# A change to a kernel

A Trainium2 kernel in Tile for eight cores. Each change is traced through the code before it is run; then its result is given, and at the end why.

## The inputs

From the reference program:

~~~python
kernel_name = 'mk_macaron_d1_jaxref_r8_261d13'
~~~

The reference program's inputs, by name, type and shape, before any split over the cores:

~~~text
L0_attn_resid: bfloat16 [4, 1024, 128]
L0_attn_W_Q: bfloat16 [128, 16, 64]
L0_attn_W_K: bfloat16 [128, 16, 64]
L0_attn_W_V: bfloat16 [128, 16, 64]
L0_attn_W_out: bfloat16 [64, 16, 128]
L0_attn_b_out: bfloat16 [128]
L0_ffn_wqkv: bfloat16 [2, 128, 1536]
L0_ffn_q_scale: bfloat16 [2, 64]
L0_ffn_k_scale: bfloat16 [2, 64]
L0_ffn_wo: bfloat16 [2, 512, 128]
L0_ffn_ln_g: bfloat16 [2, 128]
L0_ffn_ln_b: bfloat16 [2, 128]
L0_ffn_w1: bfloat16 [2, 128, 682]
L0_ffn_b1: bfloat16 [2, 682]
L0_ffn_w2: bfloat16 [2, 341, 128]
L0_ffn_b2: bfloat16 [2, 128]
~~~

## The kernel

This version passes the check below. Parts that the changes do not touch are left out, as marked.

~~~python
import math
import numpy as np
import ml_dtypes
import concourse.bass as bass
import concourse.tile as tile
from concourse import mybir
from concourse.replica_groups import get_cc_xor_peer_info
from concourse.libnrt import (
    get_dma_mask_from_physical,
    logical_to_physical_core_id,
    CoreAddress,
)
BF = mybir.dt.bfloat16
F32 = mybir.dt.float32
AF = mybir.ActivationFunctionType
OP = mybir.AluOpType
ET = mybir.EngineType
T = 580
OFF = 444
HEADS = 8
CHUNKS = [(0, 324), (324, 256)]
TILES = [(0, 68, 0, 68)] + [(4 + 64 * (m - 1), 128, 4 + 64 * m, 64) for m in range(1, 9)]
BLOCKS = [(0, 68)] + [(68 + 128 * i, 128) for i in range(4)]
SHIFT = 20.0
SUM_LO, SUM_HI = 1e-32, 1e32
HT = [(0, 128), (128, 128), (256, 85)]
def input_shard_spec():
    return {}
def _tables():
    half = np.arange(0, 64, 2, dtype=np.float64)
    inv = 1.0 / 10000.0 ** (half / 64)
    t = np.arange(T, dtype=np.float64)
    fr = t[None, :] * inv[:, None]
    base = (half + 0.4 * 64) / (1.4 * 64)
    power = (t - 288) / 32.0
    sc = base[:, None] ** power[None, :]
    c, s = np.cos(fr), np.sin(fr)
    tab = np.stack([c * sc, s * sc, c / sc, s / sc], 0)
    tab = np.tile(tab[:, None], (1, 4, 1, 1)).reshape(4, 128, T)
    return np.ascontiguousarray(tab.transpose(1, 0, 2)).astype(np.float32)
def _fallback(tc, ins, out):
    nc = tc.nc
    I32 = mybir.dt.int32
    V = nc.vector
    AX = mybir.AxisListType.X
    resid = ins["L0_attn_resid"]
    with tc.tile_pool(name="fbc", bufs=1) as cp, tc.tile_pool(name="fbw", bufs=2) as wk, tc.tile_pool(
        name="fbp", bufs=2, space=bass.MemoryType.PSUM
    ) as ps:
# ... lines 50 to 64 left out
        fcs = cp.tile([128, fcat.shape[1]], BF, name="fb_c")
        nc.sync.dma_start(out=fcs[:], in_=fd[:, :])
        IDN, BAND, TRI, FILL = fcs[:, 0:128], fcs[:, 128:384], fcs[:, 384:512], fcs[:, 512:640]
        TAB = fcs[:, 640:1664].rearrange("p (a t d) -> p a t d", a=4, t=8)
        def load(shape, src, name, np_=128):
            tl = cp.tile(shape, BF, name=name)
            nc.sync.dma_start(out=tl[0:np_], in_=src)
            return tl
        wqkv = load([128, 2, 1536], ins["L0_ffn_wqkv"][:, :, :].rearrange("l d n -> d l n"), "f_wqkv")
        w1 = load([128, 2, 682], ins["L0_ffn_w1"][:, :, :].rearrange("l d n -> d l n"), "f_w1")
        wo = cp.tile([128, 2, 4, 128], BF, name="f_wo")
        w2 = cp.tile([128, 2, 3, 128], BF, name="f_w2")
        for l in range(2):
            nc.sync.dma_start(
                out=wo[:, l], in_=ins["L0_ffn_wo"][l, :, :].rearrange("(c p) n -> p c n", p=128)
            )
            nc.sync.dma_start(
# ... lines 82 to 85 left out
        wat = cp.tile([128, 3, 1024], BF, name="f_wat")
        for i, nm in enumerate(("L0_attn_W_Q", "L0_attn_W_K", "L0_attn_W_V")):
            nc.sync.dma_start(out=wat[:, i, :], in_=ins[nm][:, :, :].rearrange("d h k -> d (h k)"))
        wout = cp.tile([128, 8, 128], BF, name="f_wout")
# ... lines 90 to 94 left out
        def row(src, n, name):
            tl = cp.tile([128, n], BF, name=name)
            nc.sync.dma_start(out=tl[:], in_=src.to_broadcast([128, n]))
            return tl
# ... lines 99 to 107 left out
        def p1():
            return ps.tile([128, 512], F32, name="f_p1", tag="f_p1", bufs=4)
        def trans(dst, src, ks):
            pt = p1()[:].bitcast(BF)
            for i, (o, w) in enumerate(ks):
                nc.tensor.transpose(pt[0:w, i * 128 : i * 128 + 128], src[:, o : o + w], IDN)
            for i, (o, w) in enumerate(ks):
                V.tensor_copy(dst[0:w, i, :], pt[0:w, i * 128 : i * 128 + 128])
        def small(n=1):
            return wk.tile([128, n], F32, name=f"f_s{n}", bufs=8)
        def ln(dst, src):
# ... lines 119 to 121 left out
            xc = wk.tile([128, 128], F32, name="f_xc")
            V.tensor_scalar(xc[:], src, m[:], None, OP.add)
            sq = wk.tile([128, 128], F32, name="f_sq")
# ... lines 125 to 131 left out
        def softmax_pv(s, n, vsrc, dst):
# ... lines 133 to 135 left out
            e = wk.tile([128, 1024], BF, name="f_e")
# ... lines 137 to 140 left out
            eT = wk.tile([128, 8, 128], BF, name="f_eT")
            nb = n // 128
            trans(eT, e, [(128 * k, 128) for k in range(nb)])
            z = p1()
            for k in range(nb):
                nc.tensor.matmul(
                    z[:, 0:64], lhsT=eT[:, k, :], rhs=vsrc(k), start=k == 0, stop=k == nb - 1
                )
            V.tensor_scalar(dst, z[:, 0:64], r[:], None, OP.mult)
        def shifted(X):
            S = wk.tile([128, 1032], BF, name="f_S", bufs=1)
            V.memset(S[64:128, 0:1], 0.0)
            for ti in range(8):
                xb = wk.tile([128, 128], BF, name="f_xb")
                V.tensor_copy(xb[:], X[:, ti, :])
                pt = p1()[:].bitcast(BF)
                nc.tensor.transpose(pt[:, 0:128], xb[:], IDN)
                V.tensor_copy(S[0:64, ti * 128 : ti * 128 + 128], pt[0:64, 0:128])
                V.tensor_copy(S[64:128, ti * 128 + 1 : ti * 128 + 129], pt[64:128, 0:128])
            return S
        def layer(X, l):
            S = shifted(X)
            qT = [wk.tile([128, 4, 1024], BF, name=f"f_qT{i}", bufs=1) for i in range(2)]
            v = wk.tile([128, 8, 512], BF, name="f_v", bufs=1)
            for ti in range(8):
                tk = slice(ti * 128, ti * 128 + 128)
                for i in range(3):
# ... lines 168 to 174 left out
                    a = wk.tile([128, 512], F32, name="f_a")
                    b = wk.tile([128, 512], F32, name="f_b")
# ... lines 177 to 189 left out
                    o = wk.tile([128, 512], BF, name="f_o")
# ... lines 191 to 198 left out
            for tq in range(8):
                o = wk.tile([128, 512], BF, name="f_ao")
                k0 = max(tq - 1, 0)
                n = (tq + 1 - k0) * 128
                for h in range(8):
# ... lines 204 to 212 left out
                    s = wk.tile([128, 1024], F32, name="f_sc")
# ... lines 214 to 217 left out
                oT = wk.tile([128, 4, 128], BF, name="f_oT")
                trans(oT, o, [(128 * k, 128) for k in range(4)])
                pt = p1()
                for k in range(4):
                    nc.tensor.matmul(
                        pt[:, 0:128], lhsT=oT[:, k, :], rhs=wo[:, l, k, :], start=k == 0, stop=k == 3
                    )
                V.tensor_tensor(X[:, tq, :], X[:, tq, :], pt[:, 0:128], OP.add)
            S = shifted(X)
            for ti in range(8):
                pt = p1()[:].bitcast(BF)
                nc.tensor.transpose(pt[:, 0:128], S[:, ti * 128 : ti * 128 + 128], IDN)
                hs = wk.tile([128, 128], F32, name="f_hs")
                V.tensor_copy(hs[:], pt[:, 0:128])
                ln(hs[:], hs[:])
                V.tensor_tensor(hs[:], hs[:], lg[l][:], OP.mult)
                hb = wk.tile([128, 128], BF, name="f_hb")
                V.tensor_tensor(hb[:], hs[:], lb[l][:], OP.add)
                hT = wk.tile([128, 1, 128], BF, name="f_hT")
                trans(hT, hb, [(0, 128)])
                ag = []
                for part in range(2):
# ... lines 240 to 247 left out
                    a = wk.tile([128, 341], F32, name=f"f_g{part}")
# ... lines 249 to 251 left out
                gg = wk.tile([128, 341], BF, name="f_gg")
                V.tensor_tensor(gg[:], ag[0][:], ag[1][:], OP.mult)
                gT = wk.tile([128, 3, 128], BF, name="f_gT")
# ... lines 255 to 262 left out
        def ffn(R):
            X = wk.tile([128, 8, 128], F32, name="f_X", bufs=1)
            for ti in range(8):
                ln(X[:, ti, :], R[:, ti, :])
            for l in range(2):
                layer(X, l)
            V.scalar_tensor_tensor(R[:], X[:], 0.5, R[:], OP.mult, OP.add)
        def causal(R):
            xT = wk.tile([128, 8, 128], BF, name="f_xT", bufs=1)
            for ti in range(8):
                xb = wk.tile([128, 128], BF, name="f_xb")
# ... lines 274 to 276 left out
            O = wk.tile([128, 8, 1024], BF, name="f_O", bufs=1)
            v = wk.tile([128, 8, 1024], BF, name="f_cv", bufs=1)
# ... lines 279 to 289 left out
            for j in range(8):
                qk = [wk.tile([128, 1024], BF, name=f"f_cq{i}", bufs=1) for i in range(2)]
# ... lines 292 to 302 left out
                for hh in range(2):
                    h = 2 * j + hh
                    r = slice(64 * hh, 64 * hh + 64)
                    for tq in range(8):
                        n = (tq + 1) * 128
                        s = wk.tile([128, 1024], F32, name="f_sc")
# ... lines 309 to 327 left out
            for tq in range(8):
                oT = wk.tile([128, 8, 128], BF, name="f_eT")
# ... lines 330 to 339 left out
        with tc.For_i(0, 4, 1) as b:
            xb = wk.tile([128, 8, 128], BF, name="f_x", bufs=1)
            nc.sync.dma_start(out=xb[:], in_=rf[bass.ds(b, 1)].squeeze(0))
            R = wk.tile([128, 8, 128], F32, name="f_R", bufs=1)
# ... lines 344 to 347 left out
            yo = wk.tile([128, 8, 128], BF, name="f_y", bufs=1)
            V.tensor_copy(yo[:], R[:])
            nc.sync.dma_start(out=of[bass.ds(b, 1)].squeeze(0), in_=yo[:])
def kernel(tc, ins, outs):
    nc = tc.nc
    A = lambda n: ins[n]
# ... lines 354 to 356 left out
    with ExitStack() as st:
        cp = st.enter_context(tc.tile_pool(name="const", bufs=1))
        wk = st.enter_context(tc.tile_pool(name="work", bufs=2))
        ps = st.enter_context(tc.tile_pool(name="psum", bufs=1, space=bass.MemoryType.PSUM))
        TSET = {AF.Ln: "natural_log_exp_and_others", AF.Exp: "natural_log_exp_and_others",
                AF.Gelu: "gelu_and_others"}
        tstate = {"set": None, "pre": None, "users": []}
        def nosync(inst, to, why):
            tc.add_manual_dep(
                inst.ins,
                to.ins.name,
                mybir.DependencyInfo(
                    mybir.DependencyClass.NoSync, mybir.DependencyReason.DATA
                ),
                reason=why,
            )
# ... lines 373 to 390 left out
        def const_np(eng, arr, name):
            d = nc.inline_tensor(arr.astype(ml_dtypes.bfloat16), name=name)
            t = cp.tile(list(arr.shape), BF, name=name + "_sb")
            eng.dma_start(out=t[:], in_=d[tuple(slice(None) for _ in arr.shape)])
            return t
# ... lines 396 to 416 left out
        sqk = cp.tile([8, 128], BF, name="sqk")
# ... lines 418 to 424 left out
        wqkv = cp.tile([128, 2, 1536], BF, name="wqkv")
        nc.scalar.dma_start(out=wqkv[:, 0, :], in_=A("L0_ffn_wqkv")[0, :, :])
        xt = cp.tile([128, 5, 128], BF, name="xt")
# ... lines 428 to 434 left out
        tabs = cp.tile([128, 4, T], BF, name="tabs")
        nc.sync.dma_start(out=tabs[:], in_=tabd[:, :, :])
        cb_ = const_np(nc.sync, cb, "masks")
        vec = cp.tile([128, 128], BF, name="vec")
        nc.vector.memset(vec[:], 0.0)
        w1 = cp.tile([128, 2, 682], BF, name="w1")
        nc.sync.dma_start(out=w1[:], in_=A("L0_ffn_w1")[:, :, :].rearrange("l d n -> d l n"))
        wo = cp.tile([128, 2, 4, 128], BF, name="wo")
        nc.sync.dma_start(
            out=wo[:], in_=A("L0_ffn_wo")[:, :, :].rearrange("l (c p) n -> p l c n", p=128)
        )
        nc.sync.dma_start(out=vec[0:2, :], in_=A("L0_ffn_ln_g")[:, :])
# ... lines 447 to 456 left out
        w2 = cp.tile([128, 2, 3, 128], BF, name="w2")
# ... lines 458 to 466 left out
        wat = cp.tile([128, 3, 512], BF, name="wat")
# ... lines 468 to 473 left out
        wout = cp.tile([128, 4, 128], BF, name="wout")
# ... lines 475 to 482 left out
        IDN = cc_[:, 0:128]
        CEN = cc_[:, 128:256]
        ONE = cc_[:, 256:384]
        BLK = cc_[:, 384:512]
        TRI = cb_[:, 0:128]
        MKL = cb_[:, 128:640].rearrange("p (r c) -> p r c", r=4)
        MKR = cb_[:, 640:1168].rearrange("p (r c) -> p r c", r=4)
        fc = cp.tile([128, 3], F32, name="fc")
# ... lines 491 to 493 left out
        IHALF = cp.tile([128, 128], BF, name="ihalf")
        def one(tag, name="ps"):
            return ps.tile([128, 512], F32, name=name, tag=tag, bufs=2)
        def sc2(name="sc"):
            return ps.tile([128, 2, 512], F32, name=name, tag="sc", bufs=2)
        def hot(pt, lhsT, rhs, n=128):
            m = lhsT.shape[-1]
            nc.tensor.matmul(
                pt[0:m, 512 - n : 512], lhsT=lhsT, rhs=rhs[:, 0:n], start=False, stop=True,
                skip_group_check=True,
            )
# ... lines 505 to 510 left out
        scol = cp.tile([128, 8], F32, name="scol")
        nc.vector.tensor_copy(scol[:], svt[:, 0:8])
        wqk = cp.tile([128, 2, 2, 2, 2, 4, 32], BF, name="wqk")
        tb = cp.tile([128, 2, 2, 2, 2, T], BF, name="tb")
# ... lines 515 to 543 left out
        col = cp.tile([128, 32], F32, name="col")
        lbb = cp.tile([128, 2], BF, name="lbb")
        LG = lambda l: col[:, l : l + 1]
        B2 = lambda l: col[:, 4 + l : 5 + l]
        BOUT = col[:, 6:7]
        def B1C(l, part, i):
            r = 16 + 2 * l + part if i == 2 else 8 + (l * 2 + part) * 2 + i
            return col[0 : HT[i][1], r : r + 1]
        w1f = cp.tile([128, 2, 682], BF, name="w1f")
        b1c = cp.tile([128, 2, 6], F32, name="b1c")
        w2h = cp.tile([128, 3, 128], BF, name="w2h")
        b2h = cp.tile([128, 1], F32, name="b2h")
        b2row = cp.tile([128, 128], F32, name="b2row")
        b2m = cp.tile([128, 128], BF, name="b2m")
        def late_setup():
            vtb = one("mm")[:].bitcast(BF)
            nc.tensor.transpose(vtb[:, 0:128], vec[:], IDN)
            nc.vector.tensor_copy(col[:], vtb[:, 0:32])
            nc.vector.tensor_copy(lbb[:], vtb[:, 2:4])
            nc.vector.tensor_scalar_mul(IHALF[:], IDN, 0.5)
            for l in range(2):
                nc.vector.tensor_scalar_mul(w1f[:, l, :], w1[:, l, :], LG(l))
                pb = one("mm")
                for part in range(2):
                    for i, (o, n) in enumerate(HT):
                        c = part * 3 + i
                        nc.tensor.matmul(
                            pb[0:n, c : c + 1],
                            lhsT=w1[:, l, part * 341 + o : part * 341 + o + n],
                            rhs=lbb[:, l : l + 1],
                            start=True,
                            stop=True,
                        )
                for part in range(2):
                    for i, (o, n) in enumerate(HT):
                        c = part * 3 + i
                        nc.vector.tensor_tensor(
                            b1c[0:n, l, c : c + 1],
                            pb[0:n, c : c + 1],
                            B1C(l, part, i),
                            OP.add,
                        )
            nc.vector.tensor_scalar_mul(w2h[:, 0:2, :], w2[:, 1, 0:2, :], 0.5)
            nc.vector.tensor_scalar_mul(w2h[0:85, 2, :], w2[0:85, 1, 2, :], 0.5)
            nc.vector.tensor_scalar_mul(b2h[:], B2(1), 0.5)
            nc.vector.tensor_copy(b2m[:], B2(1).to_broadcast([128, 128]))
            pt = one("mm")
            nc.tensor.matmul(pt[:, 0:128], lhsT=b2m[:], rhs=IHALF[:], start=True, stop=True)
            nc.vector.tensor_copy(b2row[:], pt[:, 0:128])
            layer_tables(1)
        vb = [cp.tile([128, 10, 8, 65], BF, name=f"vb{i}") for i in range(2)]
        for v in vb:
            nc.gpsimd.memset(v[:, :, :, 64:65], 1.0)
        NREC = 32
        recs = cp.tile([128, NREC, 8], F32, name="recs")
        nc.gpsimd.memset(recs[:], 1.0)
        recn = [0]
        def ln_T(src, dst, n):
            pt = one("mm")
            nc.tensor.matmul(pt[:, :n], lhsT=CEN, rhs=src, start=True, stop=True)
            hot(pt, CEN, src)
            sq = wk.tile([128, 512], BF, name="lnsq")
            actf(sq[:, :n], pt[:, :n], AF.Square)
            pv = one("mm")
            nc.tensor.matmul(pv[:, :n], lhsT=ONE, rhs=sq[:, :n], start=True, stop=True)
            hot(pv, ONE, sq)
            rs = wk.tile([128, 512], F32, name="lnlv")
            actf(rs[:, :n], pv[:, :n], AF.Ln, bias=fc[:, 0:1])
            actf(rs[:, :n], rs[:, :n], AF.Exp, scale=-0.5)
            nc.vector.tensor_tensor(dst, pt[:, :n], rs[:, :n], OP.mult)
        def skew(S, X, c0, n):
            nc.vector.tensor_copy(S[0:64, c0 : c0 + n], X[0:64, c0 : c0 + n])
            nc.vector.tensor_copy(S[64:128, c0 + 1 : c0 + 1 + n], X[64:128, c0 : c0 + n])
        def newS(name):
            S = wk.tile([128, T + 2], BF, name=name, bufs=2)
            nc.vector.memset(S[64:128, 0:1], 0.0)
            return S
        def qkv_chunk(l, S, ci, rot):
            v = vb[l]
            c0, n = CHUNKS[ci]
            cs = slice(c0, c0 + n)
            raw = wk.tile([128, 2, 2, 2, 324], BF, name="raw", tag="raw", bufs=2)
            sq = wk.tile([128, 2, 2, 2, 324], BF, name="sq", tag="sq", bufs=1)
            for qk in range(2):
                lnb = wk.tile([128, 2, 324], F32, name="lnb", bufs=2)
                rn = wk.tile([128, 2, 324], BF, name="rn", bufs=2)
                for g in range(2):
                    for half in range(2):
                        pt = one("qa")
                        nc.tensor.matmul(
                            pt[:, :n],
                            lhsT=wqk[:, l, qk, g, half, :, :].rearrange("p h d -> p (h d)"),
                            rhs=S[:, cs],
                            start=True,
                            stop=True,
                        )
                        hot(pt, wqk[:, l, qk, g, half, :, :].rearrange("p h d -> p (h d)"), S[:, cs])
                        actf(sq[:, qk, g, half, :n], pt[:, :n], AF.Square)
                        actf(raw[:, qk, g, half, :n], pt[:, :n], AF.Copy)
                for g in range(2):
                    pt = one("qa")
                    for half in range(2):
                        nc.tensor.matmul(
                            pt[:, :n],
                            lhsT=BLK,
                            rhs=sq[:, qk, g, half, :n],
                            start=half == 0,
                            stop=half == 1,
                        )
                    hot(pt, BLK, sq[:, qk, g, 0, :])
                    actf(lnb[:, g, :n], pt[:, :n], AF.Ln, scale=float(2**17))
                actf(rn[:, :, :n], lnb[:, :, :n], AF.Exp, scale=-0.5, bias=fc[:, 1:2])
                nc.vector.tensor_scalar_min(rn[:, :, :n], rn[:, :, :n], 1e12)
                for g in range(2):
                    R = rot[:, qk, g, :, cs]
                    uu = wk.tile([128, 2, 324], BF, name="u", bufs=4)
                    nc.vector.tensor_tensor(
                        uu[:, :, :n], raw[:, qk, g, ::-1, :n], tb[:, l, qk, 1, :, cs], OP.mult
                    )
                    nc.vector.tensor_tensor(
                        R, raw[:, qk, g, :, :n], tb[:, l, qk, 0, :, cs], OP.mult
                    )
                    nc.gpsimd.tensor_tensor(R, R, uu[:, :, :n], OP.add)
                    nc.vector.tensor_tensor(
                        R,
                        R,
                        rn[:, g, :n].unsqueeze(1).to_broadcast([128, 2, n]),
                        OP.mult,
                    )
            for m in (0, 2, 4) if ci == 0 else (6, 8):
                k0, nk, q0, nq = TILES[m]
                pt = one("qa")
                nc.tensor.matmul(
                    pt[0:nk, :],
                    lhsT=S[:, k0 : k0 + nk],
                    rhs=wqkv[:, l, 1024:1536],
                    start=True,
                    stop=True,
                )
                src = pt[0:nk, :].rearrange("p (h d) -> p h d", h=8)
                if m in (2, 6):
                    actf(v[0:nk, m, :, 0:64], src, AF.Copy)
                else:
                    nc.vector.tensor_copy(v[0:nk, m, :, 0:64], src)
            if ci == 0:
                nc.sync.dma_start(out=v[0:64, 1], in_=v[4:68, 0])
                nc.sync.dma_start(out=v[64:128, 1:5:2], in_=v[0:64, 2:6:2])
                nc.sync.dma_start(out=v[0:64, 3], in_=v[64:128, 2])
            else:
                nc.sync.dma_start(out=v[0:64, 5:9:2], in_=v[64:128, 4:8:2])
                nc.sync.dma_start(out=v[64:128, 5:9:2], in_=v[0:64, 6:10:2])
        def win_chunk(l, X, ci, rot, X2, S2):
            v = vb[l]
            c0, n = CHUNKS[ci]
            cs = slice(c0, c0 + n)
            tl = [m for m in range(9) if c0 <= TILES[m][2] < c0 + n]
            w0 = 68 if ci == 0 else 0
            pbs = []
            for g in range(2):
                scs = [sc2("sc") for _ in range(2)]
                for rr in range(4):
                    for h in range(4):
                        nc.tensor.matmul(
                            scs[h // 2][:, h % 2, w0 : w0 + 256].rearrange("p (w c) -> p w c", c=64),
                            lhsT=MKL[32 * h : 32 * h + 32, rr, :],
                            rhs=MKR[32 * h : 32 * h + 32, rr, 0:64]
                            .unsqueeze(1)
                            .to_broadcast([32, 4, 64]),
                            start=rr == 0,
                            stop=False,
                            skip_group_check=True,
                            tile_position=(32 * h, 0),
                        )
                if ci == 0:
                    for rr in range(3):
                        for h in range(4):
                            nc.tensor.matmul(
                                scs[h // 2][0:68, h % 2, 0:68],
                                lhsT=MKL[32 * h : 32 * h + 32, rr, 0:68],
                                rhs=MKR[32 * h : 32 * h + 32, rr, 64:132],
                                start=False,
                                stop=False,
                                skip_group_check=True,
                                tile_position=(32 * h, 0),
                            )
                for m in tl:
                    k0, nk, q0, nq = TILES[m]
                    o = q0 - c0
                    for half in range(2):
                        for h in range(4):
                            nc.tensor.matmul(
                                scs[h // 2][0:nk, h % 2, o : o + nq],
                                lhsT=rot[32 * h : 32 * h + 32, 1, g, half, k0 : k0 + nk],
                                rhs=rot[32 * h : 32 * h + 32, 0, g, half, q0 : q0 + nq],
                                start=False,
                                stop=half == 1,
                                skip_group_check=True,
                                tile_position=(32 * h, 0),
                            )
                pb = wk.tile([128, 4, 324], BF, name="pb", tag="pb", bufs=4)
                for x in range(2):
                    if ci == 0:
                        actf(pb[0:68, 2 * x : 2 * x + 2, 0:68], scs[x][0:68, :, 0:68], AF.Exp)
                    actf(
                        pb[:, 2 * x : 2 * x + 2, w0 : w0 + 256], scs[x][:, :, w0 : w0 + 256], AF.Exp
                    )
                pbs.append(pb)
            zT = wk.tile([128, 4, 324], BF, name="zT", bufs=2)
            bl = [b for b in BLOCKS if c0 <= b[0] < c0 + n]
            zs = []
            for b0, nb in bl:
                z = sc2("z")
                zs.append(z)
                ml = [m for m in tl if b0 <= TILES[m][2] < b0 + nb]
                for h in range(8):
                    for m in ml:
                        k0, nk, q0, nq = TILES[m]
                        nc.tensor.matmul(
                            z[q0 - b0 : q0 - b0 + nq, h // 4, (h % 4) * 65 : (h % 4) * 65 + 65],
                            lhsT=pbs[h // 4][0:nk, h % 4, q0 - c0 : q0 - c0 + nq],
                            rhs=v[0:nk, m, h, :],
                            start=True,
                            stop=True,
                        )
            for (b0, nb), z in zip(bl, zs):
                zv = z[0:nb, :, 0:260].rearrange("p g (h d) -> p g h d", h=4)
                rc = recs[0:nb, recn[0], :].rearrange("p (g h) -> p g h", g=2)
                recn[0] += 1
                nc.vector.reciprocal(rc, zv[:, :, :, 64])
                zn = wk.tile([128, 512], BF, name="zn", bufs=3)
                for g in range(2):
                    nc.vector.tensor_tensor(
                        zn[0:nb, g * 256 : g * 256 + 256].rearrange("p (h d) -> p h d", h=4),
                        zv[:, g, :, 0:64],
                        rc[:, g, :].unsqueeze(2).to_broadcast([nb, 4, 64]),
                        OP.mult,
                    )
                tp = sc2("tp")[:, 0, :]
                tpb = tp.bitcast(BF)
                for j in range(4):
                    nc.tensor.transpose(
                        tpb[:, j * 128 : j * 128 + nb],
                        zn[0:nb, j * 128 : j * 128 + 128],
                        cc_[0:nb, 0:nb],
                    )
                nc.vector.tensor_copy(
                    zT[:, :, b0 - c0 : b0 - c0 + nb],
                    tpb[:, 0:512].rearrange("p (j c) -> p j c", j=4)[:, :, 0:nb],
                )
            po = sc2("po")[:, 0, :]
            for j in range(4):
                nc.tensor.matmul(
                    po[:, :n], lhsT=wo[:, l, j, :], rhs=zT[:, j, :n], start=j == 0, stop=j == 3
                )
            nc.vector.tensor_tensor(X2[:, cs], po[:, :n], X[:, cs], OP.add)
            skew(S2, X2, c0, n)
        def glu_chunk(l, hn, ci):
            c0, n = CHUNKS[ci]
            ga = wk.tile([128, 3, 324], BF, name="ga", bufs=2)
            for i, (o, m) in enumerate(HT):
                if l == 1 and ci == 1 and i == 1:
                    wide = sc2("gl2")
                    pts = [wide[:, 0, :], wide[:, 1, :]]
                else:
                    pts = [one("mm") for _ in range(2)]
                for part in (1, 0):
                    nc.tensor.matmul(
                        pts[part][0:m, :n],
                        lhsT=w1f[:, l, part * 341 + o : part * 341 + o + m],
                        rhs=hn[:, :n],
                        start=True,
                        stop=True,
                    )
                    hot(pts[part], w1f[:, l, part * 341 + o : part * 341 + o + m], hn)
                gl = wk.tile([128, 324], BF, name="gl", bufs=3)
                actf(gl[0:m, :n], pts[1][0:m, :n], AF.Gelu, bias=b1c[0:m, l, 3 + i : 4 + i])
                nc.vector.scalar_tensor_tensor(
                    ga[0:m, i, :n],
                    pts[0][0:m, :n],
                    b1c[0:m, l, i : i + 1],
                    gl[0:m, :n],
                    OP.add,
                    OP.mult,
                )
            return ga
        def ffn(xT, final, hooks):
            X = wk.tile([128, T], BF, name="X0", tag="X0", bufs=2)
            S = newS("S0")
            rots = [wk.tile([128, 2, 2, 2, T], BF, name="rot", tag="rot", bufs=2)]
            res = y if final else x1
            def lnin(ci):
                c0, n = CHUNKS[ci]
                ln_T(xT[:, c0 : c0 + n], X[:, c0 : c0 + n], n)
                skew(S, X, c0, n)
            def lnmid(S2, ci):
                c0, n = CHUNKS[ci]
                hn = wk.tile([128, 324], BF, name="hn", bufs=2)
                ln_T(S2[:, c0 : c0 + n], hn[:, :n], n)
                return hn
            def out0(ga, ci, X2, X3, S3):
                c0, n = CHUNKS[ci]
                po = one("mm", "po")
                for i, (o, m) in enumerate(HT):
                    nc.tensor.matmul(
                        po[:, :n], lhsT=w2[0:m, 0, i, :], rhs=ga[0:m, i, :n], start=i == 0, stop=i == 2
                    )
                nc.vector.scalar_tensor_tensor(
                    X3[:, c0 : c0 + n], po[:, :n], B2(0), X2[:, c0 : c0 + n], OP.add, OP.add
                )
                skew(S3, X3, c0, n)
            def out1(ga, ci, X2):
                c0, n = CHUNKS[ci]
                if not final:
                    po = one("qa", "po")
                    nc.tensor.matmul(
                        po[:, :n], lhsT=IHALF[:], rhs=X2[:, c0 : c0 + n], start=True, stop=False
                    )
                    for i, (o, m) in enumerate(HT):
                        nc.tensor.matmul(
                            po[:, :n], lhsT=w2h[0:m, i, :], rhs=ga[0:m, i, :n], start=False, stop=i == 2
                        )
                    nc.vector.scalar_tensor_tensor(
                        res[:, c0 : c0 + n], po[:, :n], b2h[:], xT[:, c0 : c0 + n], OP.add, OP.add
                    )
                    return
                def tok(pos, sls):
                    for k, (po, sl) in enumerate(zip(pos, sls)):
                        nc.tensor.matmul(
                            po, lhsT=X2[:, sl], rhs=IHALF[:], start=k == 0, stop=False,
                            skip_group_check=True,
                        )
                        nc.tensor.matmul(
                            po, lhsT=xT[:, sl], rhs=IDN, start=False, stop=False, skip_group_check=True
                        )
                    for i, (o, m) in enumerate(HT):
                        for po, sl in zip(pos, sls):
                            gs = slice(sl.start - c0, sl.stop - c0, sl.step)
                            nc.tensor.matmul(
                                po, lhsT=ga[0:m, i, gs], rhs=w2h[0:m, i, :], start=False, stop=i == 2,
                                skip_group_check=True,
                            )
                if ci == 0:
                    po = one("qa", "po")
                    tok([po[0:68, 0:128]], [slice(0, 68, 1)])
                    nc.vector.tensor_tensor(res[0:68, 0:128], po[0:68, 0:128], b2row[0:68, :], OP.add)
                p0 = 64 * ci
                po = one("qa", "po")
                b0 = 68 + 256 * ci
                tok(
                    [po[p0 : p0 + 64, k * 128 : k * 128 + 128] for k in range(4)],
                    [slice(b0 + k, b0 + k + 253, 4) for k in range(4)],
                )
                nc.vector.tensor_tensor(
                    res[p0 : p0 + 64, 128:640].rearrange("p (k d) -> p k d", k=4),
                    po[p0 : p0 + 64, :].rearrange("p (k d) -> p k d", k=4),
                    b2row[p0 : p0 + 64, :].unsqueeze(1).to_broadcast([64, 4, 128]),
                    OP.add,
                )
            yield
            lnin(0)
            yield
            qkv_chunk(0, S, 0, rots[0])
            yield
            lnin(1)
            hooks.get("setup", lambda: None)()
            for l in range(2):
                X2 = wk.tile([128, T], BF, name="X2", tag="X2", bufs=2)
                S2 = newS("S2")
                if l == 0:
                    X3 = wk.tile([128, T], BF, name="X3", bufs=1)
                    S3 = newS("S3")
                win_chunk(l, X, 0, rots[l], X2, S2)
                hn = lnmid(S2, 0)
                qkv_chunk(l, S, 1, rots[l])
                if l == 1:
                    win_chunk(l, X, 1, rots[l], X2, S2)
                ga = glu_chunk(l, hn, 0)
                if l == 0:
                    out0(ga, 0, X2, X3, S3)
                    win_chunk(l, X, 1, rots[l], X2, S2)
                    hn = lnmid(S2, 1)
                else:
                    hn = lnmid(S2, 1)
                    out1(ga, 0, X2)
                    hooks.get("out0", lambda: None)()
                if l == 0:
                    rots.append(wk.tile([128, 2, 2, 2, T], BF, name="rot", tag="rot", bufs=2))
                    qkv_chunk(1, S3, 0, rots[1])
                ga = glu_chunk(l, hn, 1)
                if l == 1:
                    hooks.get("check", lambda: None)()
                if l == 0:
                    out0(ga, 1, X2, X3, S3)
                    X, S = X3, S3
                else:
                    out1(ga, 1, X2)
                    hooks.get("out1", lambda: None)()
                    hooks.get("early", lambda: None)()
        layer_tables(0)
        xT = cp.tile([128, T], BF, name="xT")
        tp = one("mm", "tp")
        tpb = tp.bitcast(BF)
        for bi, (b0, nb) in enumerate(BLOCKS):
            nc.tensor.transpose(tpb[:, b0 : b0 + nb], xt[0:nb, bi, :], cc_[0:nb, 0:nb])
        nc.vector.tensor_copy(xT[:], tpb[:, 0:T])
        xg = cp.tile([128, 1024], BF, name="xg")
        pr = cp.tile([128, T], BF, name="pr")
        yg = cp.tile([128, 8, 642], BF, name="yg")
        nc.gpsimd.memset(yg[:], 0.0)
        x1 = cp.tile([128, T], BF, name="x1")
        y = yg[:, 0, :]
        grp = [list(range(8))]
        cc = st.enter_context(
            tc.collective(replica_groups=grp, shared_outs=[xg[:], pr[:], yg[:]], sems=6)
        )
        def pair_send(sem, even, odd, acquire, keep):
            for arm in tc.SwitchCoreId([ET.Pool], n=512):
                pi = get_cc_xor_peer_info(arm.logical, 1, node_id_4=arm.node_id_4)
                src, dst = even if arm.logical % 2 == 0 else odd
                cc.remote_dma(
                    dst,
                    src,
                    remote_sem=cc.sems[sem],
                    pid=pi.peer_pid,
                    routing_id=pi.peer_routing_id,
                    dma_engine_mask=pi.peer_dma_mask,
                )
                if keep:
                    nc.gpsimd.tensor_copy(dst, src)
                inc = bin(pi.peer_dma_mask).count("1")
            cc.wait_inc(cc.sems[sem], inc, acquire=acquire)
        xn = cp.tile([128, 1024], BF, name="xn")
        QT = cp.tile([128, 4, 1024], BF, name="QT")
        pp = cp.tile([128, 1024], BF, name="pp")
        va = vb[1]
        turn = [0]
        def evac(dst, src):
            turn[0] += 1
            if turn[0] % 2:
                actf(dst, src, AF.Copy)
            else:
                nc.vector.tensor_copy(dst, src)
        KTl = []
        def lnx(segs):
            for c0, n in segs:
                ln_T(xg[:, c0 : c0 + n], xn[:, c0 : c0 + n], n)
        def proj(segs, kts):
            if not KTl:
                KTl.append(wk.tile([128, 4, 1024], BF, name="KT", tag="rot", bufs=2))
            for j in range(4):
                for i, dst in ((0, QT), (1, KTl[0])):
                    for c0, n in segs:
                        pt = one("qa")
                        nc.tensor.matmul(
                            pt[:, :n],
# ... lines 999 to 1002 left out
                        )
                        hot(pt, wat[:, i, j * 128 : j * 128 + 128], xn[:, c0 : c0 + n])
                        evac(dst[:, j, c0 : c0 + n], pt[:, :n])
            for kt in kts:
# ... lines 1007 to 1015 left out
        GROUPS = [(0, 4), (4, 2), (6, 2)]
        znts = {}
        def heads(gi, j):
            qt0, nqt = GROUPS[gi]
            if j == 0:
                znts[gi] = wk.tile([128, 4, 512], BF, name="znt", bufs=1)
            znt = znts[gi]
            KT = KTl[0]
# ... lines 1024 to 1031 left out
            for pk in packs:
# ... lines 1033 to 1046 left out
                pe = wk.tile([128, 2, 512], BF, name="pe", tag="pb", bufs=4)
                actf(pe[:, :, :o], sct[:, :, :o], AF.Exp, scale=0.125, bias=fc[:, 2:3])
                for (kt, qs, n), oo in zip(pk, offs):
                    if kt >= qt0:
                        nc.vector.tensor_tensor(
# ... lines 1052 to 1055 left out
                        )
                for (kt, qs, n), oo in zip(pk, offs):
                    for hh in range(2):
                        for qt in range(qs, qt0 + nqt):
# ... lines 1060 to 1079 left out
        def finish(gi):
            qt0, nqt = GROUPS[gi]
            znt = znts[gi]
            zT = wk.tile([128, 4, 512], BF, name="zTa", bufs=1)
            for qt in range(nqt):
                tpb = one("qa", "tp")[:].bitcast(BF)
                for j in range(4):
                    nc.tensor.transpose(
                        tpb[:, j * 128 : j * 128 + 128], znt[:, qt, j * 128 : j * 128 + 128], IDN
                    )
                nc.vector.tensor_copy(
                    zT[:, :, qt * 128 : qt * 128 + 128],
                    tpb[:, 0:512].rearrange("p (j c) -> p j c", j=4),
                )
            po = one("qa", "po")
            n = nqt * 128
            for j in range(4):
                nc.tensor.matmul(
                    po[:, :n], lhsT=wout[:, j, :], rhs=zT[:, j, :n], start=j == 0, stop=j == 3
                )
            nc.vector.tensor_copy(pp[:, qt0 * 128 : qt0 * 128 + n], po[:, :n])
        x2T = cp.tile([128, T], BF, name="x2T")
        def x2_chunk(ci):
            c0, n = CHUNKS[ci]
            own = wk.tile([128, 324], F32, name="own", bufs=1)
            o = nc.snap(hf * OFF + c0)
            nc.vector.scalar_tensor_tensor(
                own[:, :n], xg[:, bass.ds(o, n)], BOUT, pp[:, bass.ds(o, n)], OP.add, OP.add
            )
            nc.vector.tensor_tensor(x2T[:, c0 : c0 + n], own[:, :n], pr[:, c0 : c0 + n], OP.add)
# ... lines 1110 to 1134 left out
        guard = cp.tile([128, 8], F32, name="guard")
        def in_range(r0, r1, c):
            hi = wk.tile([128, NREC, 8], BF, name="chk", bufs=1)
            h, r = hi[:, r0:r1, :], recs[:, r0:r1, :]
            nc.vector.tensor_scalar(h, r, 1.0 / SUM_LO, None, OP.is_le)
            nc.vector.scalar_tensor_tensor(h, r, 1.0 / SUM_HI, h, OP.is_ge, OP.mult)
            nc.vector.tensor_reduce(
                guard[:, c : c + 1], h.rearrange("p a b -> p (a b)"), mybir.AxisListType.X, OP.min
            )
        def check_sums():
            in_range(NREC - 2, NREC, 1)
            bad = wk.tile([128, 1], BF, name="bad", bufs=1)
            nc.vector.tensor_tensor(guard[:, 2:3], guard[:, 0:1], guard[:, 1:2], OP.mult)
            nc.vector.tensor_scalar(bad[:], guard[:, 2:3], -1.0, 1.0, OP.mult, OP.add)
            pt = one("mm")
            nc.tensor.matmul(pt[:, 0:1], lhsT=ONE, rhs=bad[:], start=True, stop=True)
            nc.vector.tensor_copy(y[96:128, 640:641], pt[96:128, 0:1])
# ... lines 1152 to 1176 left out
        def store(eng, t0, n, p0, p1, s0):
            eng.dma_start(
                out=out[:, t0 : t0 + n, :].rearrange("b (p k) d -> p b (k d)", k=4),
                in_=yg[p0:p1, s0:8:2, 128:640],
            )
        def send0():
            in_range(0, NREC - 2, 0)
            gather(4, [(slice(0, 68), slice(0, 128)), (slice(0, 64), slice(128, 640))])
            nc.sync.dma_start(
                out=out[:, 0:68, :].rearrange("b p d -> p b d"), in_=yg[0:68, 0:8:2, 0:128]
            )
            store(nc.sync, 68, 256, 0, 64, 0)
            store(nc.sync, 576, 192, 16, 64, 1)
        def send1():
            gather(5, [(slice(64, 128), slice(128, 642))])
            store(nc.sync, 324, 252, 64, 127, 0)
            store(nc.scalar, 768, 256, 64, 128, 1)
# ... lines 1194 to 1236 left out
~~~

## The check

Each version is built for the chip and then run in the instruction-level simulator with its race detector on. The run must end, and the outputs must be finite and agree with the reference within bounds. A version can fail by a data race, a semaphore race, a deadlock, NaN or inf, wrong values, a read of memory that it has not written, or a refusal by the build. The simulator fills memory that was never written with NaN and refuses most reads of bytes that still belong to an earlier tile. Tile gives a tile its slot at its first write; tiles of one tag take their slots in the order in which the code first writes them, while other ready work may be reordered; a deadlock over slots is found when the kernel is built.

## Change 1, to the kernel above

~~~diff
--- before.py
+++ after.py
@@ -751,6 +751,7 @@
             zT = wk.tile([128, 4, 324], BF, name="zT", bufs=2)
             bl = [b for b in BLOCKS if c0 <= b[0] < c0 + n]
             zs = []
+            zsrc = wo[:, l].rearrange("p j d -> p (j d)")
             for b0, nb in bl:
                 z = sc2("z")
                 zs.append(z)
@@ -766,6 +767,8 @@
                             stop=True,
                         )
             for (b0, nb), z in zip(bl, zs):
+                hot(z[:, 0, :], IDN[:, 0:nb], zsrc, 248)
+            for (b0, nb), z in zip(bl, zs):
                 zv = z[0:nb, :, 0:260].rearrange("p g (h d) -> p g h d", h=4)
                 rc = recs[0:nb, recn[0], :].rearrange("p (g h) -> p g h", g=2)
                 recn[0] += 1
@@ -795,6 +798,8 @@
                 nc.tensor.matmul(
                     po[:, :n], lhsT=wo[:, l, j, :], rhs=zT[:, j, :n], start=j == 0, stop=j == 3
                 )
+            for j in range(2):
+                hot(po, wo[:, l, 3, :], zT[:, 3, :], 128)
             nc.vector.tensor_tensor(X2[:, cs], po[:, :n], X[:, cs], OP.add)
             skew(S2, X2, c0, n)
         def glu_chunk(l, hn, ci):
~~~

### Trace

1. The hunks, in order.
 - Hunk 1 adds `zsrc = wo[:, l].rearrange("p j d -> p (j d)")`, a [128, 512] BF16 view of SBUF tile `wo`.
 - Hunk 2 adds a loop before normalisation: `hot(z[:, 0, :], IDN[:, 0:nb], zsrc, 248)` for each z tile (tag "sc", bufs=2, two banks each), touching the first bank.
 - Hunk 3 adds two `hot(po, wo[:, l, 3, :], zT[:, 3, :], 128)` after the four `po` matmuls, also tag "sc".

2. Operands of hunk 1 and 2. `wo` is [128, 2, 4, 128], so `wo[:, l]` is [128, 4, 128], contiguous, and merges to 512. `rhs[:, 0:248]` lies inside it. `wo` is filled whole by the DMA `out=wo[:]` before first use. IDN is `cc_[:, 0:128]`, already a transpose operand; its load is in left-out lines. Both are 128-partition BF16 SBUF operands, legal for TensorE. `hot` takes an AP already in `glu_chunk` (`wide[:, 0, :]`).

3. Do the new columns overwrite z results? `hot` writes `pt[0:m, 512 - n : 512]`, here columns 264:512 of bank 0, rows 0:nb. The real results end at 3*65+65 = 260. The DVE reads `z[0:nb, :, 0:260]`. Columns 260 to 263 stay untouched and unread, so values are unaffected.

4. What does `start=False` add onto? Each z matmul has `start=True`, and the Trainium skill's PSUM page says such a matmul clears the bits of the whole 2 KiB bank over the quadrants written. Block (0, 68): m=0 writes rows 0:68, quadrants 0 to 2, the same as the hot with m=68. Blocks of 128: rows 0:64 and 64:128, all four quadrants, for h=0..3 in bank 0. Bits at 264:512 are clear, so the hot overwrites. Neither stale data nor NaN is accumulated. Its own `start=False` clears no bits of columns 0:260, and no later matmul accumulates there.

5. Slots are the serious place. For ci=0, `bl` is (0,68), (68,128), (196,128): three z tiles on two slots. z2 is first written before, in code order, hot(z0). z2 needs z0's slot, and z0's release now needs hot(z0) as well as the DVE reads. Does PE therefore wait on itself?

6. Testing that. hot(z0) depends on z0's matmuls, `wo` and IDN, nothing of z2. First writes within a tag are held to code order; hot(z0) is not a first write and depends on nothing of z2, so it is ready work that may go ahead of z2's blocked matmul. Then reciprocal and multiplies of z0 run, z0 is released, and z2 takes the slot. The printed code already needs such bypassing: tp0 needs z1's slot after z2 took z0's, while z1's readers stand behind the `zT` copy of tp0 on DVE. hot(z1) is ready in the same way, so tp0 gets z1's slot; tp1 then takes a slot freed by z2's readers or by tp0's copy, and tp2 the next one free. No cycle closes. For ci=1 there are two blocks, (324,128) and (452,128), and both fit.

7. Could PE write bank 0 while DVE reads it? The hot stands before `nc.vector.reciprocal(rc, ...)` on the same tile, and same-bank accesses of two engines within a tensor are serialised. TensorE to TensorE in the bank follows queue order; K=68 and K=128 operands both start at partition 0, so there are no differing row tiles.

8. Hunk 3. `po` gets :n, 324 or 256, from j=0..3; the hot writes 384:512, disjoint. j=0 with `start=True` over 128 rows clears the bank's bits; the first hot overwrites, and the second adds onto it, finite. `rhs` is `zT[:, 3, 0:128]`: for ci=0, columns 0:68 come from block 0 and 68:196 from block 1; for ci=1, 0:128 come from its first block. All are written before `po`'s matmuls read them. `X2` reads only `po[:, :n]`, after the hots and ordered by bank.

9. Weighing. No new tile is allocated, so space is unchanged. Output columns 248 and 128 stay within one bank. The riskiest new access is hot(z0), standing behind z2's first write; it is closed because it needs nothing from z2 and is free to be scheduled first. The residual risk is a slot deadlock at build. The forecast is a pass.

Verdict before the run: it passes the check (chance of passing: 80 in 100).

### Result

The version passed the check.

## Why change 1 passed

A near version read memory that it had not written, or went out of bounds:

~~~text
concourse.bass_interp.WorkerFailure: Worker process crashed during simulation: 1 (exit code 1), 2 (exit code 1), 3 (exit code 1), 4 (exit code 1), 5 (exit code 1), 6 (exit code 1), 7 (exit code 1), 8 (exit code 1)
Worker 1 raised RuntimeError: Attempt to read data for psum tensor z_663 (id: 30) accessed memory that's potentially conflicting with
- sc_587 (line 498, id: 28)
(The other workers' errors are in this exception's `raised`, and on stderr.)
~~~

From that version to this one:

~~~diff
--- before.py
+++ after.py
@@ -767,6 +767,6 @@
                             stop=True,
                         )
-            for z in zs:
-                hot(z[:, 0, :], IDN, zsrc[:, 0:248], 248)
+            for (b0, nb), z in zip(bl, zs):
+                hot(z[:, 0, :], IDN[:, 0:nb], zsrc, 248)
             for (b0, nb), z in zip(bl, zs):
                 zv = z[0:nb, :, 0:260].rearrange("p g (h d) -> p g h d", h=4)
~~~

The easiest place to break was the row extent of the added `hot(z[:, 0, :], IDN[:, 0:nb], zsrc, 248)`. `hot` uses `start=False`, and a matmul without the first flag adds onto PSUM wherever the bit is set (Trainium skill, PSUM). So every row it writes needs bits cleared earlier by this z tile.

For block (0, 68), `ml` holds only m=0, whose matmuls are `start=True` and write rows 0:68. By the skill page they clear bank 0 over quadrants 0 to 2, so rows 0 to 95. `IDN[:, 0:nb]` gives m=68, and the hot stays within those rows and overwrites columns 264:512. The 128-row blocks are covered by two 64-row halves. Nobody reads those columns: the reads stop at 260.

The near version passed whole `IDN`, so m was 128 on every z. For the first block, rows 96:128 had no clearing matmul, and adding there is a read of bytes left by the slot's earlier user. That matches the message: a read for `z_663` conflicting with `sc_587`, both of tag "sc". The message gives no rows, but the repair changes the call only where nb is 68, since `IDN[:, 0:128]` is `IDN` itself, so `z_663` is the 68-row tile. Changing `zsrc[:, 0:248]` to `zsrc` does nothing, since `hot` slices `rhs[:, 0:n]`.

On a chip. No chip run of this version is shown, and a pass in the simulator leaves that open.

The trace in hindsight. The deciding step is 4: it sets the 68 rows of m=0 against "the hot with m=68" and finds the bits clear at 264:512, which is exactly what the near version lacked. Recounted: 3*65+65 = 260, 512-248 = 264, 512-128 = 384, and three z tiles on two slots for ci=0, two for ci=1.

Step 9 put slot order forward as the riskiest point; the near run shows that the row extent was the narrower margin. The pass settles the slot doubt of steps 5 and 6: the build found no deadlock. Step 2 notes that the load of `cc_`, behind IDN, is in left-out lines.

To carry over. When a filler matmul with `start=False` is added to a PSUM tile that has just been written, compare its output rows, by 32-partition quadrant, with the rows that a `start=True` matmul of the same tile wrote in that bank, above all for a short first block.
